# A change to a kernel

A Trainium2 kernel in raw Bass for eight cores. Each change is traced through the code before it is run; then its result is given, and at the end why.

## The inputs

From the reference program:

~~~python
kernel_name = 'mk_sandwich_d1_jaxref_2048_fbd073'
def setup_inputs(seed: int = 0):
    np.random.seed(seed)
    _w = jnp.asarray
    def _L0_attn_setup():
        import jax, jax.numpy as jnp
        import numpy as np
        D_INNER = 2048
        D_STATE = 16
        key = jax.random.key(seed)
        k1, k2 = jax.random.split(key)
        B, L = (4, 2048)
        x = jax.random.normal(k1, (B, L, D_INNER), dtype=jnp.float32)
        A_init = jnp.arange(1, D_STATE + 1, dtype=jnp.float32)
        A_log = jnp.log(jnp.broadcast_to(A_init[None, :], (D_INNER, D_STATE)))
        D = jnp.ones((D_INNER,), dtype=jnp.float32)
        fan_in = D_INNER
        bound = 1.0 / np.sqrt(fan_in)
        W_xproj = jax.random.uniform(k2, (D_INNER + 2 * D_STATE, D_INNER), minval=-bound, maxval=bound, dtype=jnp.float32)
        return {'x': x, 'A_log': A_log, 'D': D, 'W_xproj': W_xproj}
    _L0_attn_in = _L0_attn_setup()
    def _L0_ffn_setup():
        import jax, jax.numpy as jnp
        import numpy as np
        EPS_LN = 1e-05
        EPS_ACT = 1e-05
        EPS_W = 1e-08
        def _layer_norm(x):
            mu = jnp.mean(x, axis=-1, keepdims=True)
            xc = x - mu
            var = jnp.mean(xc * xc, axis=-1, keepdims=True)
            return xc * jax.lax.rsqrt(var + EPS_LN)
        def _activation_quant(x):
            scale = 127.0 / jnp.clip(jnp.max(jnp.abs(x), axis=-1, keepdims=True), EPS_ACT)
            return jnp.clip(jnp.round(x * scale), -128, 127) / scale
        def _weight_quant(w):
            scale = jnp.clip(jnp.mean(jnp.abs(w)), EPS_W)
            return jnp.clip(jnp.round(w / scale), -1, 1) * scale
        def _bitlinear(x, w, b):
            xn = _layer_norm(x)
            xq = _activation_quant(xn)
            wq = _weight_quant(w)
            return jnp.einsum('bsd,fd->bsf', xq, wq) + b
        key = jax.random.key(seed)
        k1, k2, k3, k4, k5 = jax.random.split(key, 5)
        d_model, d_ff = (2048, 8192)
        B, S = (4, 2048)
        x = jax.random.normal(k1, (B, S, d_model), dtype=jnp.float32)
        lim1 = 1.0 / np.sqrt(d_model)
        lim2 = 1.0 / np.sqrt(d_ff)
        w1 = jax.random.uniform(k2, (d_ff, d_model), jnp.float32, -lim1, lim1)
        b1 = jax.random.uniform(k3, (d_ff,), jnp.float32, -lim1, lim1)
        w2 = jax.random.uniform(k4, (d_model, d_ff), jnp.float32, -lim2, lim2)
        b2 = jax.random.uniform(k5, (d_model,), jnp.float32, -lim2, lim2)
        return {'x': x, 'w1': w1, 'b1': b1, 'w2': w2, 'b2': b2}
    _L0_ffn_in = _L0_ffn_setup()
    _d = {
        "L0_attn_x": _L0_attn_in["x"],
        "L0_attn_A_log": _L0_attn_in["A_log"],
        "L0_attn_D": _L0_attn_in["D"],
        "L0_attn_W_xproj": _L0_attn_in["W_xproj"],
        "L0_ffn_w1": _L0_ffn_in["w1"],
        "L0_ffn_b1": _L0_ffn_in["b1"],
        "L0_ffn_w2": _L0_ffn_in["w2"],
        "L0_ffn_b2": _L0_ffn_in["b2"],
    }
    _x0 = _d["L0_attn_x"]
    _d["L0_attn_x"] = jax.random.normal(jax.random.fold_in(jax.random.key(seed), 1), (8, 2048, 2048), dtype=_x0.dtype)
    del _x0
    return _d
~~~

## The kernel

This version passes the check below. Parts that the changes do not touch are left out, as marked.

~~~python
import contextlib
import numpy as np
import concourse.bass as bass
import concourse.mybir as mybir
from concourse.bass_utils import run_bass_kernel_spmd
F32 = mybir.dt.float32
BF16 = mybir.dt.bfloat16
FP8 = mybir.dt.float8e4
AF = mybir.ActivationFunctionType
ALU = mybir.AluOpType
AX = mybir.AxisListType
T = 2048
D = 2048
NST = 16
FF = 8192
TC = 256
NCH = T // TC
NTB = T // 128
ND = D // 128
NK = NCH * ND
# ... lines 21 to 28 left out
NPE = 4
NPC = 6
NGU = (NST - NPE) // 2
# ... lines 32 to 49 left out
def build_nc():
# ... lines 51 to 56 left out
    app_h = dram("app", [128, ND * NST], kind="ExternalInput")
# ... lines 58 to 68 left out
    bc_h = dram("bc_s", [NCH, 2 * NST * TC])
# ... lines 70 to 91 left out
    epsc = sb("epsc", 128, 1)
# ... lines 93 to 105 left out
    eps2c = sb("eps2c", 128, 1)
    base = place["at"]
    ps = [nc.alloc_psum_tensor(f"pb{i}", [128, 512], F32)[:, :] for i in range(8)]
    tbank = [ps[6].bitcast(BF16), ps[7].bitcast(BF16)]
# ... lines 110 to 112 left out
    wxt = [sb(f"wxt{i}", 128, ND * 128) for i in range(2)]
    xlt = [xlt0, sb("xlt1", 128, ND * TC)]
    bbf = sb("bbf", 128, (NST - NPE) * TC)
    diag = sb("diag", 128, 2 * NPE * 128)
    place["at"] = max(place["at"], xq1_at + NTB * D * 2)
    h0_at = place["at"]
    hbf0 = sb("hbf0", 128, NST * TC)
    c_at = place["at"]
    cbf = sb("cbf", 128, NST * TC)
    u_at = place["at"]
    ub = sb("ub", 128, (NST - NPE) * TC)
    asb = [sb(f"asb{i}", 128, 2 * TC) for i in range(NPE // 2)]
# ... lines 125 to 127 left out
    dtb = [sb(f"dtb{i}", 128, TC) for i in range(2)]
    h1_at = place["at"]
    hbf = [hbf0, sb("hbf1", 128, NST * TC)]
# ... lines 131 to 135 left out
    dxt = [sb(f"dxt{i}", 128, TC) for i in range(2)]
    dxx = [sb(f"dxx{i}", 128, TC) for i in range(2)]
    wxbc = sb("wxbcT", 128, ND * 32)
    app = sb("appT", 128, ND * NST)
    hst = sb("hst", 128, ND * NST)
    ws_at = place["at"]
    ws = [sb(f"wsl{i}", 128, WS) for i in range(2)]
    wq = [sb(f"wq{i}", 128, WS, FP8) for i in range(2)]
    dxq = [sb(f"dxq{i}", 128, TC) for i in range(2)]
    bcb = sb("bcb", 32, TC)
    ysd = sb("ysd", 128, TC)
# ... lines 147 to 156 stand in the diff
    w1s = [sbat(f"w1s{i}", 128, ND * 512, FP8, w1_at[i]) for i in range(3)]
    gp = [sbat(f"gp{i}", 128, 1024, F32, ws_at + 8192 + 4096 * i) for i in range(3)]
    xq2 = [sbat(f"xq2_{i}", 128, 1024, BF16, u_at + 8192 + 2048 * i) for i in range(2)]
    wqs = [sbat(f"wqs{i}", 128, W2S, FP8, u_at + 8192 + W2S * i) for i in range(4)]
    b1b = [sbat(f"b1b{i}", 128, 512, F32, sp_at + 2048 * i) for i in range(2)]
    hb = [sbat(f"hb{i}", 128, 512, F32, c_at + 2048 * i) for i in range(3)]
    gb = [sbat(f"gb{i}", 128, 512, F32, c_at + 6144 + 2048 * i) for i in range(4)]
    gbn = sbat("gbn", 128, NTB * NFS * 6, F32, ws_at)
    gmx = sbat("gmx", 128, NTB * NFS, F32, ws_at + 6144)
# ... lines 166 to 195 left out
    s_me = sem("misc_ev")
    s_wxl = [sem(f"wxt_in{i}") for i in range(2)]
    s_xp = sem("xproj")
    s_ab = sem("sp_abs")
    s_se = sem("sp_exp")
    s_sp = sem("sp_ln")
    s_dt = sem("dt_out")
# ... lines 203 to 206 left out
    s_cl = [sem(f"c_in{i}") for i in range(2)]
    s_a = sem("a_exp")
    s_u = sem("u_out")
    s_uq = sem("u_pe")
    s_dT = sem("dx_tr")
    s_de = sem("dx_tr_ev")
# ... lines 213 to 215 left out
    s_hc = sem("hc_out")
    s_hp = sem("h_end_pool")
    s_hcp = sem("hc_out_pool")
# ... lines 219 to 253 left out
    order = [("x", 0, g) for g in range(8)] + [("bc", 0), ("bt", 0)]
    for c in range(NCH):
        if c == 2:
            order.append(("w", 0))
        if c >= 1:
            order += [("q", 2 * c - 2, h) for h in range(2)]
            order += [("q", 2 * c - 1, h) for h in range(2)]
        if c + 1 < NCH:
            order += [("x", c + 1, g) for g in range(8)] + [("bc", c + 1), ("bt", c + 1)]
# ... lines 263 to 268 stand in the diff
    slices += [("round", 0, i) for i in range(NW)] + [("sum", 1, i) for i in range(4, NW)]
    first_of = {}
    at = 0
    for k in range(NK):
# ... lines 273 to 278 stand in the diff
        return w2_h[i // 16, :, (i % 16) * WS:(i % 16 + 1) * WS]
    nmr_order = [("x", 0)]
    for c in range(NCH):
        if c >= 1:
            nmr_order.append(("y", c - 1))
        if c + 1 < NCH:
            nmr_order.append(("x", c + 1))
    nmr_order.append(("y", NCH - 1))
    nmr_at = {key: i + 1 for i, key in enumerate(nmr_order)}
    late = (NTB - 2, NTB - 1)
    ff = [(fs, tb) for fs in range(2) for tb in range(NTB - 2)]
    ff += [(fs, tb) for fs in range(2) for tb in late]
# ... lines 291 to 304 left out
    def sp_wxt(e, k):
        if k >= 2:
            e.wait_ge(s_xp, k - 1)
        e.dma_start(out=wxt[k % 2], in_=wxpt_h[k % ND, :, :]).then_inc(s_wxl[k % 2], 16)
# ... lines 309 to 312 left out
    def sp_bc_store(e, c):
        evicted(e, ("bc", c))
        e.dma_start(out=bc_h[c, :].rearrange("(n t) -> n t", n=32),
                    in_=bcb[0:32, :]).then_inc(s_bcs, 16)
    def sp_b_loads(e, c):
        e.wait_ge(s_bcs, 16 * (c + 1))
        for g in range(NGU):
            if c >= 1:
                e.wait_ge(s_u, NGU * (c * ND - 1) + g + 1)
            at = (NPE + 2 * g) * TC
# ... lines 323 to 339 stand in the diff
    def sp_xq_store(e, tb):
        evicted(e, ("q", tb, 1))
        e.dma_start(out=xq1_h[tb, :, :], in_=xqs).then_inc(s_xst, 16)
    def sp_ssm(e):
        sp_tokens(e, 0)
        e.dma_start(out=wxbc, in_=wxbc_h[:, :]).then_inc(s_wxb, 16)
        sp_wxt(e, 0)
        sp_wxt(e, 1)
        sp_weight(e, 0)
# ... lines 349 to 362 stand in the diff
            if dh == 5 and c >= 1:
                sp_xq_store(e, 2 * c - 2)
            if dh == 5 and c + 1 < NCH:
                if c >= 1:
                    e.wait_ge(s_xq, 2 * c)
                else:
                    e.wait_ge(s_mt, misc[("x", 0, 7)] + 1)
                sp_tokens(e, c + 1)
            if dh == 6 and c >= 1:
                sp_xq_store(e, 2 * c - 1)
            if dh == 12:
                if c + 1 < NCH:
                    e.wait_ge(s_mt, misc[("x", c + 1, 7)] + 1)
                else:
                    e.wait_ge(s_xq, 2 * c)
                sp_tokens(e, c)
            for n in range(first_of[k], first_of[k + 1]):
                if slices[n][0] == "round":
                    sp_weight_store(e, n)
            for n in range(first_of[k] + 2, min(first_of[k + 1] + 2, first_of[NK])):
# ... lines 383 to 389 stand in the diff
                    in_=xq1_h[4 * q:4 * q + n, :, :].rearrange("b p d -> p b d")
                    ).then_inc(s_x1l[q], 16)
    def sp_w1(e, fs):
        e.dma_start(out=w1s[fs % 3], in_=wq1_h[fs, :, :]).then_inc(s_w1l[fs % 3], 16)
    def sp_b1(e, fs):
        e.dma_start(out=b1b[fs % 2], in_=b1_h[fs * 512:(fs + 1) * 512]
                    .partition_broadcast(128)).then_inc(s_b1[fs % 2], 16)
    def sp_first(e):
        e.wait_ge(s_xst, 16 * (NTB - 2))
        e.wait_ge(s_xp, NK)
        sp_xq1(e, 0, 4)
        sp_xq1(e, 1, 4)
        e.wait_ge(s_dtx, NK)
        e.wait_ge(s_dxx, NK)
        sp_xq1(e, 2, 4)
        e.wait_ge(s_u, NGU * NK)
# ... lines 406 to 408 left out
        e.wait_ge(s_ys, NK - 1)
        sp_w1(e, 1)
        sp_w1(e, 2)
        e.wait_ge(s_a, NST * NK)
        for fs in range(2):
            sp_b1(e, fs)
        e.wait_ge(s_sc, NST * NK)
# ... lines 416 to 442 left out
    def sp_ffn(e):
        for i, (fs, tb) in enumerate(ff):
# ... lines 445 to 447 left out
                if i == 8:
                    for t in late:
                        sp_r1_store(e, t)
                if i == 2 * NTB - 4:
                    e.wait_ge(s_wo, first_of[NK])
# ... lines 453 to 478 left out
        e.dma_start(out=b2b, in_=b2_h[:].partition_broadcast(128)).then_inc(s_b2, 16)
# ... lines 480 to 490 left out
    def rstd_of(e, k, lo, n, eps):
        e.wait_ge(s_var, k + 1)
        e.activation(out=lnv[:, lo:lo + n], in_=vag[:, 2 * lo + 1:2 * (lo + n):2], func=AF.Ln,
                     bias=eps[:, 0:1]).then_inc(s_lv, 1)
        e.wait_ge(s_lv, k + 1)
        e.activation(out=rpw[:, lo:lo + n], in_=lnv[:, lo:lo + n], func=AF.Exp,
                     scale=halfn[:, 0:1]).then_inc(s_pow, 1)
    def act_slice(e, n, step):
        kind, m, i = slices[n]
        if kind == "sum":
            e.wait_ge(s_wl[n % 2], 16 * (n // 2 + 1))
            e.activation(out=ws[n % 2], in_=ws[n % 2], func=AF.Abs,
                         accum_out=wsum[:, m * NW + i:m * NW + i + 1]).then_inc(s_wo, 1)
        elif step == 0:
            e.wait_ge(s_wl[n % 2], 16 * (n // 2 + 1))
            if i == 0:
                e.wait_ge(s_wi, 1)
            e.activation(out=ws[n % 2], in_=ws[n % 2], func=AF.Identity,
                         scale=winv[:, 0:1], bias=magp[:, 0:1]).then_inc(s_wv, 1)
        else:
            e.wait_ge(s_wv, i + 1)
            if i >= 2:
                e.wait_ge(s_wst[i % 2], 16 * (i // 2))
            e.activation(out=wq[i % 2], in_=ws[n % 2], func=AF.Sign, bias=magn[:, 0:1],
# ... lines 515 to 521 stand in the diff
            tt, q = divmod(g, 4)
            if c >= 2 and g == 0:
                e.wait_ge(s_dtx, ND * (c - 1))
                e.wait_ge(s_dxx, ND * (c - 1))
                e.wait_ge(s_xp, ND * (c - 1))
            dst = xlt[c % 2].rearrange("p (a t) -> p a t", t=TC)
            e.activation(out=dst[:, 4 * q:4 * q + 4, tt * 128:(tt + 1) * 128],
                         in_=src.rearrange("p (a t) -> p a t", t=128),
                         func=AF.Copy).then_inc(s_me, 1)
        elif key[0] == "bc":
            c = key[1]
            if c >= 1:
                e.wait_ge(s_bcs, 16 * c)
                e.wait_ge(s_mt, misc[("bt", c - 1)] + 1)
            e.activation(out=bcb[0:32, :], in_=src[0:32, 0:TC], func=AF.Copy).then_inc(s_me, 1)
        elif key[0] == "bt":
            c = key[1]
            if c >= 1:
                e.wait_ge(s_dg, c)
            e.activation(out=bts.rearrange("p (b n) -> p b n", b=2),
                         in_=src[:, 0:64].rearrange("p (b n) -> p b n", b=2)[:, :, 0:NPE],
                         func=AF.Copy).then_inc(s_me, 1)
        elif key[0] == "q":
            _, tb, h = key
            if h == 0 and tb >= 1 and tb not in late:
                e.wait_ge(s_xst, 16 * tb)
            if tb in late:
                dst = xq1t[:, tb * D + h * 1024:tb * D + (h + 1) * 1024]
            else:
                dst = xqs[:, h * 1024:(h + 1) * 1024]
            e.activation(out=dst, in_=src.bitcast(BF16), func=AF.Copy).then_inc(s_me, 1)
        else:
            m = key[1]
            e.activation(out=wtot[:, m:m + 1], in_=src[:, 0:1], func=AF.Copy).then_inc(s_me, 1)
# ... lines 556 to 562 stand in the diff
            dst = ysd.rearrange("p (t d) -> p t d", t=2)
        else:
            dst = ybf.rearrange("p (t d) -> p t d", t=2)[:, :, dh * 128:(dh + 1) * 128]
        e.activation(out=dst, in_=y_ps.rearrange("p (t d) -> p t d", t=2),
                     func=AF.Copy).then_inc(s_ye, 1)
    def act_y_first(e, c):
        e.wait_ge(s_r1, 2 * c)
        e.wait_ge(s_ye, ND * c + 1)
        e.activation(out=ybf.rearrange("p (t d) -> p t d", t=2)[:, :, 0:128],
                     in_=ysd.rearrange("p (t d) -> p t d", t=2), func=AF.Copy).then_inc(s_yc, 1)
    def act_softplus(e, k, step):
        sp_ = spt[k % 2]
        if step == 0:
# ... lines 576 to 582 stand in the diff
        else:
            e.wait_ge(s_se, k + 1)
            e.activation(out=sp_, in_=sp_, func=AF.Ln, bias=1.0).then_inc(s_sp, 1)
    def act_decay(e, k, n):
        g = 16 * k + n
        dh = k % ND
        if n == 0:
            e.wait_ge(s_dt, k + 1)
        if n < NPE:
            dst = asb[n // 2][:, (n % 2) * TC:(n % 2 + 1) * TC]
            if k >= 1 and n % 2 == 0:
                e.wait_ge(s_sc, g - 14)
        else:
            dst = a_ps[g % 8]
            if g >= 8 and n % 2 == 0:
                e.wait_ge(s_sc, g - 6)
        e.activation(out=dst, in_=dtb[k % 2], func=AF.Exp,
                     scale=app[:, dh * NST + n:dh * NST + n + 1]).then_inc(s_a, 1)
    def act_dx_evict(e, k):
# ... lines 602 to 608 stand in the diff
            e.wait_ge(s_ys, k - 1)
        e.activation(out=dxx[k % 2], in_=xlt[c % 2][:, dh * TC:(dh + 1) * TC],
                     func=AF.Identity, scale=dpp[:, dh:dh + 1]).then_inc(s_dxx, 1)
    def act_rest(e, k):
        c, dh = divmod(k, ND)
        if dh == 1 and c >= 1:
            act_norm_y(e, c - 1)
# ... lines 616 to 638 stand in the diff
            e.activation(out=tok[tt], in_=tok[tt], func=AF.Identity, scale=rpw[:, tt:tt + 1],
                         bias=nmr[:, tt:tt + 1]).then_inc(s_xap, 1)
    def act_round(e, tb):
        tk = tok[tb % 2]
        e.wait_ge(s_qa, tb + 1)
        e.activation(out=tk, in_=tk, func=AF.Identity, scale=sst[:, 5:6],
                     bias=magp[:, 0:1]).then_inc(s_qr, 1)
        if tb >= 1:
# ... lines 647 to 649 left out
    def act_ssm(e):
        kr = 0
        e.wait_ge(s_app, 16)
        e.activation(out=app, in_=app, func=AF.Exp).then_inc(s_ea, 1)
        e.wait_ge(s_const, 5)
        rstd_of(e, kr, 0, 2, epsc)
        kr += 1
        act_norm_x(e, 0)
        for g in range(8):
# ... lines 659 to 688 stand in the diff
            if k + 1 < NK:
                act_dxx(e, k + 1)
# ... lines 691 to 702 stand in the diff
        act_y(e, NK - 1)
        act_evict(e, ("w", 1))
        rstd_of(e, kr, 0, 2, epsc)
        act_norm_y(e, NCH - 1)
        return kr + 1
    def act_norm_y(e, c):
        e.wait_ge(s_nmr, nmr_at[("y", c)])
        for tt in range(2):
# ... lines 711 to 713 left out
    def act_v2(e, j):
# ... lines 715 to 718 left out
        if dq < 2:
            dst = w2s[dq][:, (j % 32) * W2S:(j % 32 + 1) * W2S]
        else:
            dst = wqs[j % 4]
# ... lines 723 to 725 left out
        e.activation(out=dst, in_=gp[j % 3], func=AF.Sign, bias=magn[:, 0:1],
                     saturate=False).then_inc(s_v2s, 1)
    def act_t2(e, tile, k):
# ... lines 729 to 738 left out
        e.activation(out=xq2t[tile % 2][:, k * 1024:(k + 1) * 1024], in_=tbank[g % 2],
                     func=AF.Copy).then_inc(s_x2e, 1)
    def act_ffn(e, kr):
        for i in range(NG1):
# ... lines 743 to 749 left out
            if i == 6:
                rstd_of(e, kr, 0, 2, eps2c)
                kr += 1
            if i == 12:
                act_round(e, late[0])
            if i == 17:
                act_evict(e, ("q", late[0], 0))
                act_evict(e, ("q", late[0], 1))
            if i == 18:
                act_round(e, late[1])
            if i == 24:
                act_evict(e, ("q", late[1], 0))
                act_evict(e, ("q", late[1], 1))
            if v2_at(i) is not None:
                act_v2(e, v2_at(i))
            if i - (NG1 - NTB) == 1:
                rstd_of(e, kr, 0, 1, epsc)
            if 4 <= i - (NG1 - NTB) < 12:
                act_t2(e, 0, i - (NG1 - NTB) - 4)
        rstd_of(e, kr + 1, 1, NTB - 1, epsc)
        for tile in range(NTB):
# ... lines 771 to 773 left out
            rstd_of(e, kr + 2 + tile, tile, 1, epsc)
    def act(e):
        kr = act_ssm(e)
        act_ffn(e, kr)
    def dve(e):
# ... lines 779 to 783 left out
        def stats2(src0, src1):
            ch.settle()
            for t, src in enumerate((src0, src1)):
                for i in range(4):
                    ch.mark(e.bn_stats(bnst[:, 24 * t + 6 * i:24 * t + 6 * (i + 1)],
                                       src[:, 512 * i:512 * (i + 1)]))
# ... lines 790 to 805 left out
        def weight_sum(m):
            e.wait_ge(s_wo, NW if m == 0 else first_of[NK])
            e.reduce_sum(sst[:, 6 + m:7 + m], wsum[:, m * NW:(m + 1) * NW],
                         AX.X).then_inc(s_wr, 1)
        def weight_scale(m):
            evicted(e, ("w", m))
# ... lines 812 to 815 left out
        def norm_x(c, part):
            if part == 0:
# ... lines 818 to 826 left out
        def finish_y(c, part):
            if part == 0:
                e.wait_ge(s_ye, ND * (c + 1))
                stats2(ybf[:, 0:D], ybf[:, D:2 * D])
            elif part == 1:
                for tt in range(2):
                    yt = ybf[:, tt * D:(tt + 1) * D]
                    e.wait_ge(s_yn, 2 * c + tt + 1)
                    e.wait_ge(s_tl[tt], 16 * min(2 * c + 3, 2 * NCH))
                    e.tensor_add(tok[tt], yt, tok[tt]).then_inc(s_r1, 1)
            elif part == 2:
                e.wait_ge(s_r1, 2 * c + 2)
                stats2(tok[0], tok[1])
            else:
                tt = part - 3
# ... lines 842 to 848 left out
                if tb >= 1:
                    e.wait_ge(s_qr, tb)
                scales(sst[:, 4:5], rpw[:, tt:tt + 1], 1, 0, LN2, sst[:, 5:6],
                       dq1[:, tb:tb + 1], gtm)
                if tb in late:
                    put(e.tensor_scalar(out=dq1[:, tb:tb + 1], in0=dq1[:, tb:tb + 1],
                                        scalar1=wsc[:, 0:1], scalar2=None, op0=ALU.mult))
                e.engine_nop().then_inc(s_qa, 1)
# ... lines 857 to 865 stand in the diff
            if c >= 1:
                e.wait_ge(s_uq, NPE // 2 * c * ND)
            e.tensor_mul(diag.rearrange("p (n t) -> p n t", n=2 * NPE),
                         bts.unsqueeze(2).to_broadcast([128, 2 * NPE, 128]),
                         ident.unsqueeze(1).to_broadcast([128, 2 * NPE, 128])).then_inc(s_dg, 1)
        def ssm():
            norm_x(0, 0)
            norm_x(0, 1)
# ... lines 874 to 879 stand in the diff
                    finish_y(c - 1, 0)
                if dh == 2 and c >= 1:
                    finish_y(c - 1, 2)
                if dh == 7 and c + 1 < NCH:
                    norm_x(c + 1, 0)
                if k == 2 * ND:
                    weight_sum(0)
                if k == 2 * ND + 2:
# ... lines 888 to 890 left out
                    e.wait_ge(s_ys, k - 1)
                if c >= 1:
                    e.wait_ge(s_hs, k - ND + 1)
                    e.wait_ge(s_hp, k - ND + 1)
                for n in range(NST):
                    g = 16 * k + n
                    if n % 2 == 0:
                        if n < NPE:
# ... lines 899 to 905 stand in the diff
                    else:
                        decay = a_ps[g % 8]
                        gain = ub[:, (n - NPE) * TC:(n - NPE + 1) * TC]
                    e.tensor_tensor_scan(
# ... lines 910 to 917 stand in the diff
                        neg_mean()
                    if n == 12 and dh == 7 and c + 1 < NCH:
                        norm_x(c + 1, 1)
                e.wait_ge(s_sc, 16 * (k + 1))
                e.tensor_copy(hst[:, dh * NST + NPC:(dh + 1) * NST],
                              h[:, (NPC + 1) * TC - 1:NST * TC:TC]).then_inc(s_hs, 1)
                if dh == 0:
                    e.wait_ge(s_cl[1], 16 * (c + 1))
                e.wait_ge(s_hs, k + 1)
                e.tensor_mul(h[:, NPC * TC:NST * TC], h[:, NPC * TC:NST * TC],
                             cbf[:, NPC * TC:NST * TC]).then_inc(s_hc, 1)
# ... lines 929 to 934 left out
                if k == NK - 4:
# ... lines 936 to 939 left out
            finish_y(NCH - 1, 0)
# ... lines 941 to 964 left out
        def g_scales(lo, n):
            e.wait_ge(s_pow, vr.n)
            scales(gam[:, lo:lo + n], rpw[:, lo:lo + n], n, 1, 1.0, qa2[:, lo:lo + n],
                   dq2[:, lo:lo + n], gtm)
            put(e.tensor_copy(mn2[:, lo:lo + n], vag[:, 2 * lo:2 * (lo + n):2]))
# ... lines 970 to 981 left out
        def ffn1():
            for i, (fs, tb) in enumerate(ff):
                if i == 1:
                    neg_mean()
                if i == 5:
                    finish_y(NCH - 1, 1)
                if i == 7:
                    finish_y(NCH - 1, 2)
                if i == 13:
                    finish_y(NCH - 1, 3)
                if i == 19:
                    finish_y(NCH - 1, 4)
# ... lines 994 to 998 left out
                e.scalar_tensor_tensor(out=hb[i % 3], in0=ps[i % 4], scalar=dq1[:, tb:tb + 1],
# ... lines 1000 to 1013 left out
        def ffn2():
            for tile in range(NTB):
                for dq in range(NDQ):
# ... lines 1017 to 1022 left out
                    e.scalar_tensor_tensor(out=yb[:, dq * 512:(dq + 1) * 512], in0=ps[dq],
# ... lines 1024 to 1039 left out
        e.memset(epsc, EPS).then_inc(s_const, 1)
# ... lines 1041 to 1043 left out
        e.memset(eps2c, EPS2).then_inc(s_const, 1)
# ... lines 1045 to 1050 left out
    def pool_dx(e, k):
        c, dh = divmod(k, ND)
        e.wait_ge(s_dt, k + 1)
        if k >= 2:
            e.wait_ge(s_u, NGU * (k - 1))
            e.wait_ge(s_dT, k - 1)
        e.tensor_mul(dxt[k % 2], dtb[k % 2],
                     xlt[c % 2][:, dh * TC:(dh + 1) * TC]).then_inc(s_dtx, 1)
    def pool_u(e, k, g):
        c, dh = divmod(k, ND)
        if dh == 0:
            e.wait_ge(s_bl[g], 16 * (c + 1))
        if k >= 1:
            e.wait_ge(s_sc, 16 * (k - 1) + NPE + 2 * g + 2)
        if g == 0:
            e.wait_ge(s_dtx, k + 1)
        e.tensor_mul(ub[:, 2 * g * TC:2 * (g + 1) * TC].rearrange("p (n t) -> p n t", n=2),
                     dxt[k % 2].unsqueeze(1).to_broadcast([128, 2, TC]),
                     bbf[:, 2 * g * TC:2 * (g + 1) * TC]
                     .rearrange("p (n t) -> p n t", n=2)).then_inc(s_u, 1)
    def pool_hc(e, k):
        c, dh = divmod(k, ND)
        h = hbf[k % 2]
        e.wait_ge(s_sc, 16 * k + NPC)
        e.tensor_copy(hst[:, dh * NST:dh * NST + NPC],
                      h[:, TC - 1:NPC * TC:TC]).then_inc(s_hp, 1)
        if dh == 0:
            e.wait_ge(s_cl[0], 16 * (c + 1))
        e.wait_ge(s_hp, k + 1)
        e.tensor_mul(h[:, 0:NPC * TC], h[:, 0:NPC * TC], cbf[:, 0:NPC * TC]).then_inc(s_hcp, 1)
    def pool(e):
# ... lines 1082 to 1094 stand in the diff
        for tile in range(NTB):
            if tile >= 1:
                e.wait_ge(s_os, 16 * tile)
            e.dma_start(out=res, in_=r1_h[tile, :, :]).then_inc(s_rl, 16)
            e.wait_ge(s_o, tile + 1)
            e.dma_start(out=out_h[tile * 128:(tile + 1) * 128, :], in_=res).then_inc(s_os, 16)
# ... lines 1101 to 1109 stand in the diff
            e.wait_ge(s_xap, 2 * c + tt + 1)
            for j in range(4):
                dc = 4 * q + j
                mm = e.matmul(dst[:, j * 128:(j + 1) * 128],
                              tok[tt][:, dc * 128:(dc + 1) * 128], ident[:, :],
                              start=True, stop=True, is_transpose=True)
        elif key[0] == "bt":
            c = key[1]
            evicted(e, ("bc", c))
            for tb in range(2):
                mm = e.matmul(dst[:, tb * 32:(tb + 1) * 32], bcb[0:32, tb * 128:(tb + 1) * 128],
                              ident[0:32, 0:32], start=True, stop=True, is_transpose=True)
        elif key[0] == "q":
            _, tb, h = key
            e.wait_ge(s_xq, tb + 1)
            for j in range(8):
                dc = h * 8 + j
                mm = e.matmul(dst.bitcast(BF16)[:, j * 128:(j + 1) * 128],
                              xqb[:, dc * 128:(dc + 1) * 128], identb[:, :],
                              start=True, stop=True, is_transpose=True)
        else:
            m = key[1]
            e.wait_ge(s_wr, m + 1)
            mm = e.matmul(dst[:, 0:1], ones[:, :], sst[:, 6 + m:7 + m], start=True, stop=True)
# ... lines 1134 to 1143 stand in the diff
                          xlt[c % 2][:, dc * TC:(dc + 1) * TC],
                          start=(dc == 0), stop=(dc == ND - 1))
        if half == 1:
# ... lines 1147 to 1156 stand in the diff
        c, dh = divmod(k, ND)
        e.wait_ge(s_de, k + 1)
        if dh == 0:
            e.wait_ge(s_dg, c + 1)
        for j in range(NPE // 2):
            if k >= 1:
                e.wait_ge(s_sc, 16 * (k - 1) + 2 * j + 10)
            dst = ps[j].rearrange("p (n t) -> p n t", n=2)
            for tb in range(2):
                at = (tb * NPE + 2 * j) * 128
                mm = e.matmul(dst[:, :, tb * 128:(tb + 1) * 128],
                              dxq[k % 2][:, tb * 128:(tb + 1) * 128],
# ... lines 1169 to 1186 stand in the diff
        e.wait_ge(s_hc, k + 1)
# ... lines 1188 to 1194 stand in the diff
                e.matmul(dst, h[:, n * TC + tt * 128:n * TC + (tt + 1) * 128], ident[:, :],
                         start=(n == 0), stop=False, is_transpose=True)
            mm = e.matmul(dst, dxx[k % 2][:, tt * 128:(tt + 1) * 128], ident[:, :],
                          start=False, stop=True, is_transpose=True)
        mm.then_inc(s_ys, 1)
    def pe_ssm(e):
        for g in range(8):
            pe_misc(e, ("x", 0, g))
        e.wait_ge(s_wxb, 16)
# ... lines 1204 to 1238 stand in the diff
        pe_misc(e, ("w", 1))
    def pe_t2(e, tile, k):
        g = tile * 8 + k
        e.wait_ge(s_xq2, g + 1)
        if g >= 2:
            e.wait_ge(s_x2e, g - 1)
        for j in range(8):
            mm = e.matmul(tbank[g % 2][:, j * 128:(j + 1) * 128],
                          xq2[g % 2][:, j * 128:(j + 1) * 128], identb[:, :],
                          start=True, stop=True, is_transpose=True)
        mm.then_inc(s_t2, 1)
    def pe_ffn(e):
        for i, (fs, tb) in enumerate(ff):
                if i == 18:
                    pe_misc(e, ("q", late[0], 0))
                    pe_misc(e, ("q", late[0], 1))
                if i == 25:
                    pe_misc(e, ("q", late[1], 0))
                    pe_misc(e, ("q", late[1], 1))
                if tb == 0:
                    e.wait_ge(s_w1l[fs % 3], 16 * (fs // 3 + 1))
                if fs == 0 and tb in late:
                    evicted(e, ("q", tb, 1))
                elif fs == 0 and tb % 4 == 0:
# ... lines 1263 to 1265 left out
                for dc in range(ND):
                    mm = e.matmul(ps[i % 4],
                                  xq1t[:, tb * D + dc * 128:tb * D + (dc + 1) * 128],
                                  w1s[fs % 3][:, dc * 512:(dc + 1) * 512],
                                  start=(dc == 0), stop=(dc == ND - 1))
                mm.then_inc(s_m1, 1)
                if fs == NFS - 1 and 4 <= tb < 12:
                    pe_t2(e, 0, tb - 4)
        for tile in range(NTB):
            for dq in range(NDQ):
# ... lines 1276 to 1283 left out
                for fc in range(NFC):
                    if dq == 0 and fc % 8 == 0:
                        e.wait_ge(s_x2e, tile * 8 + fc // 8 + 1)
                    mm = e.matmul(ps[dq], xq2t[tile % 2][:, fc * 128:(fc + 1) * 128],
                                  w2s[dq][:, fc * 512:(fc + 1) * 512],
                                  start=(fc == 0), stop=(fc == NFC - 1))
                    if fc == NFC - 1:
                        mm.then_inc(s_m2, 1)
# ... lines 1292 to 1307 left out
def _host_prep(L0_attn_A_log, L0_attn_D, L0_attn_W_xproj, L0_ffn_w1, L0_ffn_w2):
# ... lines 1309 to 1315 left out
    return {
# ... lines 1317 to 1320 left out
        "app": np.ascontiguousarray(
            alog.reshape(ND, 128, NST).transpose(1, 0, 2).reshape(128, ND * NST)),
# ... lines 1323 to 1341 left out
~~~

## The check

Each version is built for the chip and then run in the instruction-level simulator with its race detector on. The run must end, and the outputs must be finite and agree with the reference within bounds. A version can fail by a data race, a semaphore race, a deadlock, NaN or inf, wrong values, a read of memory that it has not written, or a refusal by the build. The simulator fills memory that was never written with NaN and refuses most reads of bytes that still belong to an earlier tile.

## Change 1, to the kernel above

~~~diff
--- before.py
+++ after.py
@@ -147,10 +147,9 @@
     bts = sb("bts", 128, 2 * NPE)
     dpp = sb("dppT", 128, ND)
     a_ps = [ps[i // 2][:, (i % 2) * TC:(i % 2 + 1) * TC] for i in range(8)]
-    x_ps = ps[4][:, 0:TC]
+    x_ps = [ps[4][:, 0:TC], ps[6][:, 0:TC]]
+    d_ps = [ps[4][:, TC:2 * TC], ps[6][:, TC:2 * TC]]
     y_ps = ps[5][:, 0:TC]
-    d_ps = ps[5][:, TC:2 * TC]
-    m_ps = [ps[6], ps[7]]
     w2_at = [h1_at, y_at, xq1_at, xq1_at + 32768]
     xq1t = sbat("xq1t", 128, NTB * D, BF16, xq1_at)
     w1_at = [u_at, h0_at, h0_at + 8192]
@@ -263,6 +262,8 @@
     order.append(("w", 1))
     order += [("q", NTB - 2, h) for h in range(2)] + [("q", NTB - 1, h) for h in range(2)]
     misc = {key: i for i, key in enumerate(order)}
+    def m_ps(key):
+        return ps[6] if key in (("q", NTB - 2, 0), ("q", NTB - 1, 0)) else ps[7]
     def evicted(e, key):
         e.wait_ge(s_me, misc[key] + 1)
     slices = [("sum", 0, i) for i in range(NW)] + [("sum", 1, i) for i in range(4)]
@@ -273,6 +274,14 @@
         first_of[k] = at
         at += 1 if slices[at][0] == "round" else 2
     first_of[NK] = at
+    a_order = [(0, n) for n in range(8)]
+    for k in range(NK):
+        for n in range(8, NST, 2):
+            a_order += [(k, n), (k, n + 1)]
+            if n - 8 < NPE:
+                a_order += [(k + 1, n - 8), (k + 1, n - 7)]
+        a_order += [(k + 1, n) for n in range(NPE, 8)]
+    a_at = {kn: i + 1 for i, kn in enumerate(a_order)}
     def w_src(m, i):
         if m == 0:
             return w1_h[i // 4, :, (i % 4) * WS:(i % 4 + 1) * WS]
@@ -323,17 +332,18 @@
             e.dma_start(out=bbf[:, 2 * g * TC:2 * (g + 1) * TC],
                         in_=bc_h[c, at:at + 2 * TC].partition_broadcast(128)
                         ).then_inc(s_bl[g], 16)
-    def sp_c_loads(e, c):
-        if c >= 1:
-            e.wait_ge(s_hcp, c * ND)
-        e.dma_start(out=cbf[:, 0:NPC * TC],
-                    in_=bc_h[c, 4096:4096 + NPC * TC].partition_broadcast(128)
-                    ).then_inc(s_cl[0], 16)
-        if c >= 1:
-            e.wait_ge(s_hc, c * ND)
-        e.dma_start(out=cbf[:, NPC * TC:NST * TC],
-                    in_=bc_h[c, 4096 + NPC * TC:8192].partition_broadcast(128)
-                    ).then_inc(s_cl[1], 16)
+    def sp_c_load(e, c, part):
+        if part == 0:
+            if c >= 1:
+                e.wait_ge(s_hcp, c * ND)
+            lo, hi = 0, NPC * TC
+        else:
+            if c >= 1:
+                e.wait_ge(s_hc, c * ND)
+            lo, hi = NPC * TC, NST * TC
+        e.dma_start(out=cbf[:, lo:hi],
+                    in_=bc_h[c, 4096 + lo:4096 + hi].partition_broadcast(128)
+                    ).then_inc(s_cl[part], 16)
     def sp_r1_store(e, tb):
         e.wait_ge(s_r1, tb + 1)
         e.dma_start(out=r1_h[tb, :, :], in_=tok[tb % 2]).then_inc(s_rst[tb % 2], 16)
@@ -349,14 +359,15 @@
         sp_weight(e, 1)
         sp_bc_store(e, 0)
         sp_b_loads(e, 0)
-        sp_c_loads(e, 0)
+        sp_c_load(e, 0, 0)
+        sp_c_load(e, 0, 1)
         sp_wxt(e, 2)
         for k in range(NK):
             c, dh = divmod(k, ND)
-            if dh == 0 and c >= 1:
-                sp_c_loads(e, c)
             if k + 3 < NK:
                 sp_wxt(e, k + 3)
+            if dh == 0 and c >= 1:
+                sp_c_load(e, c, 1)
             if dh == 2 and c >= 1:
                 sp_r1_store(e, 2 * c - 2)
                 sp_r1_store(e, 2 * c - 1)
@@ -383,7 +394,9 @@
                 sp_weight(e, n)
             if dh == 14 and c + 1 < NCH:
                 sp_bc_store(e, c + 1)
+            if dh == 15 and c + 1 < NCH:
                 sp_b_loads(e, c + 1)
+                sp_c_load(e, c + 1, 0)
         sp_first(e)
     def sp_xq1(e, q, n):
         e.dma_start(out=xq1t.rearrange("p (b d) -> p b d", b=NTB)[:, 4 * q:4 * q + n, :],
@@ -515,7 +528,7 @@
                          saturate=False).then_inc(s_wo, 1)
     def act_evict(e, key):
         i = misc[key]
-        src = m_ps[i % 2]
+        src = m_ps(key)
         e.wait_ge(s_mt, i + 1)
         if key[0] == "x":
             _, c, g = key
@@ -556,7 +569,6 @@
     def act_y(e, k):
         c, dh = divmod(k, ND)
         e.wait_ge(s_ys, k + 1)
-        e.wait_ge(s_dT, min(k + 3, NK))
         if dh == 0 and c >= 1:
             if c >= 2:
                 e.wait_ge(s_yc, c - 1)
@@ -576,7 +588,7 @@
             e.wait_ge(s_xp, k + 1)
             if k >= 2:
                 e.wait_ge(s_dt, k - 1)
-            e.activation(out=sp_, in_=x_ps, func=AF.Abs).then_inc(s_ab, 1)
+            e.activation(out=sp_, in_=x_ps[k % 2], func=AF.Abs).then_inc(s_ab, 1)
         elif step == 1:
             e.wait_ge(s_ab, k + 1)
             e.activation(out=sp_, in_=sp_, func=AF.Exp, scale=-1.0).then_inc(s_se, 1)
@@ -602,7 +614,7 @@
         e.wait_ge(s_dT, k + 1)
         if k >= 2:
             e.wait_ge(s_uq, NPE // 2 * (k - 1))
-        e.activation(out=dxq[k % 2], in_=d_ps, func=AF.Copy).then_inc(s_de, 1)
+        e.activation(out=dxq[k % 2], in_=d_ps[k % 2], func=AF.Copy).then_inc(s_de, 1)
     def act_dxx(e, k):
         c, dh = divmod(k, ND)
         if k >= 2:
@@ -616,23 +628,26 @@
         if dh == 3 and c >= 1:
             act_round(e, 2 * c - 2)
         if dh == 4 and c >= 1:
-            act_evict(e, ("q", 2 * c - 2, 0))
             act_evict(e, ("q", 2 * c - 2, 1))
             act_round(e, 2 * c - 1)
         if dh == 5 and c >= 1:
-            act_evict(e, ("q", 2 * c - 1, 0))
             act_evict(e, ("q", 2 * c - 1, 1))
         if dh == 7 and c + 1 < NCH:
             act_norm_x(e, c + 1)
         if k == 2 * ND:
             act_evict(e, ("w", 0))
         if 8 <= dh <= 11 and c + 1 < NCH:
-            act_evict(e, ("x", c + 1, 2 * (dh - 8)))
             act_evict(e, ("x", c + 1, 2 * (dh - 8) + 1))
         if dh == 13 and c + 1 < NCH:
             act_evict(e, ("bc", c + 1))
         if dh == 14 and c + 1 < NCH:
             act_evict(e, ("bt", c + 1))
+    def act_early(e, k):
+        c, dh = divmod(k, ND)
+        if dh in (4, 5) and c >= 1:
+            act_evict(e, ("q", 2 * c - 6 + dh, 0))
+        if 8 <= dh <= 11 and c + 1 < NCH:
+            act_evict(e, ("x", c + 1, 2 * (dh - 8)))
     def act_norm_x(e, c):
         e.wait_ge(s_nmr, nmr_at[("x", c)])
         for tt in range(2):
@@ -659,30 +674,35 @@
             act_evict(e, ("x", 0, g))
         act_evict(e, ("bc", 0))
         act_evict(e, ("bt", 0))
-        for step in range(3):
-            act_softplus(e, 0, step)
+        for k in range(2):
+            for step in range(3):
+                act_softplus(e, k, step)
         e.wait_ge(s_an, 1)
         e.wait_ge(s_dpp, 16)
         for n in range(8):
             act_decay(e, 0, n)
         act_dx_evict(e, 0)
         act_dxx(e, 0)
-        for step in range(3):
-            act_softplus(e, 1, step)
         for k in range(NK):
             c, dh = divmod(k, ND)
             first, end = first_of[k], first_of[k + 1]
-            for n in range(8, NST):
+            if k + 1 < NK:
+                act_dx_evict(e, k + 1)
+            for n in range(8, NST, 2):
                 act_decay(e, k, n)
+                act_decay(e, k, n + 1)
+                if n < 14 and k + 2 < NK:
+                    act_softplus(e, k + 2, (n - 8) // 2)
+                if n - 8 < NPE and k + 1 < NK:
+                    act_decay(e, k + 1, n - 8)
+                    act_decay(e, k + 1, n - 7)
+                if n == 10:
+                    act_early(e, k)
+                if n == 10 and (dh in (1, 2) and c >= 1 or dh == 7 and c + 1 < NCH):
+                    rstd_of(e, kr, 0, 2, epsc if dh != 2 else eps2c)
+                    kr += 1
                 if n == 12 and dh == 2 and c >= 1:
                     act_y_first(e, c)
-                if n == 11 and (dh in (1, 2) and c >= 1 or dh == 7 and c + 1 < NCH):
-                    rstd_of(e, kr, 0, 2, epsc if dh != 2 else eps2c)
-                    kr += 1
-            if k + 1 < NK:
-                act_dx_evict(e, k + 1)
-                for n in range(NPE):
-                    act_decay(e, k + 1, n)
             if k >= 1:
                 act_y(e, k - 1)
             act_rest(e, k)
@@ -691,12 +711,9 @@
             heavy = c >= 1 and dh in (1, 3, 4) or dh == 7
             if not heavy:
                 act_slice(e, first, 0)
-            for step in range(3):
-                if k + 2 < NK:
-                    act_softplus(e, k + 2, step)
-                if k + 1 < NK and step < 2:
-                    act_decay(e, k + 1, NPE + 2 * step)
-                    act_decay(e, k + 1, NPE + 2 * step + 1)
+            if k + 1 < NK:
+                for n in range(NPE, 8):
+                    act_decay(e, k + 1, n)
             if heavy:
                 act_slice(e, first, 0)
             act_slice(e, end - 1, 1)
@@ -857,9 +874,9 @@
         def step_size(k):
             e.wait_ge(s_sp, k + 1)
             if k >= 2:
-                e.wait_ge(s_a, 16 * (k - 1))
+                e.wait_ge(s_a, a_at[(k - 2, NST - 1)])
                 e.wait_ge(s_dtx, k - 1)
-            e.scalar_tensor_tensor(out=dtb[k % 2], in0=x_ps, scalar=0.0,
+            e.scalar_tensor_tensor(out=dtb[k % 2], in0=x_ps[k % 2], scalar=0.0,
                                    in1=spt[k % 2], op0=ALU.max, op1=ALU.add).then_inc(s_dt, 1)
         def b_diag(c):
             evicted(e, ("bt", c))
@@ -874,6 +891,7 @@
             e.wait_ge(s_ident, 16)
             b_diag(0)
             step_size(0)
+            step_size(1)
             for k in range(NK):
                 c, dh = divmod(k, ND)
                 if dh == 1 and c >= 1:
@@ -899,7 +917,7 @@
                             e.wait_ge(s_uq, NPE // 2 * k + n // 2 + 1)
                         else:
                             e.wait_ge(s_u, NGU * k + (n - NPE) // 2 + 1)
-                        e.wait_ge(s_a, g + 2)
+                        e.wait_ge(s_a, a_at[(k, n + 1)])
                     if n < NPE:
                         decay = asb[n // 2][:, (n % 2) * TC:(n % 2 + 1) * TC]
                         gain = a_ps[g % 8]
@@ -910,8 +928,8 @@
                         out=h[:, n * TC:(n + 1) * TC], data0=decay, data1=gain,
                         initial=hst[:, dh * NST + n:dh * NST + n + 1],
                         op0=ALU.mult, op1=ALU.add).then_inc(s_sc, 1)
-                    if n == 1 and k + 1 < NK:
-                        step_size(k + 1)
+                    if n == 13 and k + 2 < NK:
+                        step_size(k + 2)
                     if n == 8 and dh == 15 and c + 1 < NCH:
                         b_diag(c + 1)
                     if n == 12 and dh == 1 and c >= 1:
@@ -1082,13 +1100,14 @@
         pool_dx(e, 0)
         for g in range(NGU):
             pool_u(e, 0, g)
+        pool_dx(e, 1)
         for k in range(NK):
-            if k + 1 < NK:
-                pool_dx(e, k + 1)
             pool_hc(e, k)
             if k + 1 < NK:
                 for g in range(NGU):
                     if g == 2:
+                        if k + 2 < NK:
+                            pool_dx(e, k + 2)
                         e.wait_ge(s_hc, k + 1)
                     pool_u(e, k + 1, g)
         e.wait_ge(s_gx, NG1)
@@ -1101,9 +1120,11 @@
         e.wait_ge(s_os, 16 * NTB)
     def pe_misc(e, key):
         i = misc[key]
-        dst = m_ps[i % 2]
-        if i >= 2:
+        dst = m_ps(key)
+        if key[0] == "q" and key[1] in late:
             e.wait_ge(s_me, i - 1)
+        elif i >= 1:
+            e.wait_ge(s_me, i)
         if key[0] == "x":
             _, c, g = key
             tt, q = divmod(g, 4)
@@ -1134,10 +1155,10 @@
         mm.then_inc(s_mt, 1)
     def pe_bc(e, c, half):
         i = misc[("bc", c)]
-        dst = m_ps[i % 2]
+        dst = m_ps(("bc", c))
         if half == 0:
-            if i >= 2:
-                e.wait_ge(s_me, i - 1)
+            if i >= 1:
+                e.wait_ge(s_me, i)
             evicted(e, ("x", c, 7))
         for dc in range(8 * half, 8 * half + 8):
             mm = e.matmul(dst[0:32, 0:TC], wxbc[:, dc * 32:(dc + 1) * 32],
@@ -1147,10 +1168,8 @@
             mm.then_inc(s_mt, 1)
     def pe_dx(e, k):
         e.wait_ge(s_dtx, k + 1)
-        if k >= 1:
-            e.wait_ge(s_de, k)
         for tb in range(2):
-            mm = e.matmul(d_ps[:, tb * 128:(tb + 1) * 128], dxt[k % 2][:, tb * 128:(tb + 1) * 128],
+            mm = e.matmul(d_ps[k % 2][:, tb * 128:(tb + 1) * 128], dxt[k % 2][:, tb * 128:(tb + 1) * 128],
                           ident[:, :], start=True, stop=True, is_transpose=True)
         mm.then_inc(s_dT, 1)
     def pe_u(e, k):
@@ -1169,18 +1188,20 @@
                               diag[:, at:at + 256].rearrange("p (n t) -> p n t", n=2),
                               start=True, stop=True)
             mm.then_inc(s_uq, 1)
-    def pe_xproj(e, k):
+    def pe_xproj(e, k, half):
         c, dh = divmod(k, ND)
-        e.wait_ge(s_wxl[k % 2], 16 * (k // 2 + 1))
-        if k >= 1:
-            e.wait_ge(s_dt, k)
-        if dh == 0:
-            evicted(e, ("x", c, 7))
-        for dc in range(ND):
-            mm = e.matmul(x_ps, wxt[k % 2][:, dc * 128:(dc + 1) * 128],
+        if half == 0:
+            e.wait_ge(s_wxl[k % 2], 16 * (k // 2 + 1))
+            if k >= 2:
+                e.wait_ge(s_de, k - 1)
+            if dh == 0:
+                evicted(e, ("x", c, 7))
+        for dc in range(8 * half, 8 * half + 8):
+            mm = e.matmul(x_ps[k % 2], wxt[k % 2][:, dc * 128:(dc + 1) * 128],
                           xlt[c % 2][:, dc * TC:(dc + 1) * TC],
                           start=(dc == 0), stop=(dc == ND - 1))
-        mm.then_inc(s_xp, 1)
+        if half == 1:
+            mm.then_inc(s_xp, 1)
     def pe_ysum(e, k):
         h = hbf[k % 2]
         e.wait_ge(s_hcp, k + 1)
@@ -1188,7 +1209,6 @@
         e.wait_ge(s_dxx, k + 1)
         if k >= 1:
             e.wait_ge(s_ye, k)
-        e.wait_ge(s_de, min(k + 2, NK))
         for tt in range(2):
             dst = y_ps[:, tt * 128:(tt + 1) * 128]
             for n in range(NST):
@@ -1204,35 +1224,37 @@
         pe_bc(e, 0, 0)
         pe_bc(e, 0, 1)
         pe_misc(e, ("bt", 0))
-        pe_xproj(e, 0)
-        pe_xproj(e, 1)
+        for k in range(2):
+            pe_xproj(e, k, 0)
+            pe_xproj(e, k, 1)
         pe_dx(e, 0)
         pe_u(e, 0)
         for k in range(NK):
             c, dh = divmod(k, ND)
-            if k >= 1:
-                pe_ysum(e, k - 1)
+            if k + 2 < NK:
+                pe_xproj(e, k + 2, 0)
             if k + 1 < NK:
                 pe_dx(e, k + 1)
+            if k + 2 < NK:
+                pe_xproj(e, k + 2, 1)
             if k == 2 * ND:
                 pe_misc(e, ("w", 0))
-            if dh == 4 and c >= 1:
-                pe_misc(e, ("q", 2 * c - 2, 0))
-                pe_misc(e, ("q", 2 * c - 2, 1))
-            if dh == 5 and c >= 1:
-                pe_misc(e, ("q", 2 * c - 1, 0))
-                pe_misc(e, ("q", 2 * c - 1, 1))
+            if dh in (4, 5) and c >= 1:
+                pe_misc(e, ("q", 2 * c - 6 + dh, 0))
             if 8 <= dh <= 11 and c + 1 < NCH:
                 pe_misc(e, ("x", c + 1, 2 * (dh - 8)))
-                pe_misc(e, ("x", c + 1, 2 * (dh - 8) + 1))
             if dh == 12 and c + 1 < NCH:
                 pe_bc(e, c + 1, 0)
             if dh == 13 and c + 1 < NCH:
                 pe_bc(e, c + 1, 1)
             if dh == 14 and c + 1 < NCH:
                 pe_misc(e, ("bt", c + 1))
-            if k + 2 < NK:
-                pe_xproj(e, k + 2)
+            if k >= 1:
+                pe_ysum(e, k - 1)
+            if dh in (4, 5) and c >= 1:
+                pe_misc(e, ("q", 2 * c - 6 + dh, 1))
+            if 8 <= dh <= 11 and c + 1 < NCH:
+                pe_misc(e, ("x", c + 1, 2 * (dh - 8) + 1))
             if k + 1 < NK:
                 pe_u(e, k + 1)
         pe_ysum(e, NK - 1)
~~~

### Trace

1. Hunks in order.
- PSUM map: `x_ps` and `d_ps` become pairs in ps[4]/ps[6], `y_ps` is alone in ps[5]. New `m_ps(key)` gives ps[7], or ps[6] for two late keys.
- `a_order`/`a_at`: a table of `s_a` values per (k, n).
- SP: `sp_c_loads` is split in two; part 0 and the B loads move to dh 15.
- ACT: Abs and `act_dx_evict` index by k % 2; `act_y` loses its `s_dT` wait; `act_early` is new; the decay order is interleaved, with softplus(k+2) between pairs.
- DVE: `step_size` uses `a_at` and runs two ahead, at n == 13; the scan wait becomes `a_at[(k, n + 1)]`.
- Pool: `pool_dx` runs two ahead.
- PE: misc waits for the previous eviction; `pe_dx` loses its `s_de` wait, xproj is split in halves and waits on `s_de`, `pe_ysum` loses its `s_de` wait and moves later.

2. ps[4]/ps[6] sharing. Does the removed `s_de` wait in `pe_dx` expose a collision? For one bank: xproj(k) raises `s_xp`, Abs waits for it, `step_size(k)` waits `s_sp` k+1, `pool_dx(k)` waits `s_dt` k+1, `pe_dx(k)` waits `s_dtx` k+1, and `act_dx_evict(k)` waits `s_dT` k+1. The next writer, xproj(k+2), does `e.wait_ge(s_de, k - 1)`, which is k+1 in terms of the old index. Each access to the bank follows the previous one, as the Trainium skill's PSUM page demands by bank and quadrant. `pe_dx(k+1)` sits between the halves of xproj(k+2) but lies in the other bank, so its start flag cannot clear the open group's bits.

3. ps[5]. Removed: the `s_dT` wait in `act_y` and the `s_de` wait in `pe_ysum`. Both guarded `d_ps` in that bank, which has moved. What remains is `s_ye` k before ysum(k) and `s_ys` k+1 before the read; these alternate.

4. ps[7]. For ordinary keys `e.wait_ge(s_me, i)` means that all earlier misc items are evicted. For ("q", 14, 0), index i, the wait is i-1, so ("w", 1) may still be in ps[7], but this key writes ps[6]; the last ps[6] reader, `act_dx_evict(127)`, is covered by `pe_u(127)` waiting `s_de` 128. ("q", 14, 1) then waits until w is evicted. The late pairs are ordered.

5. Does the new misc order lock PE and ACT? At dh 8 PE does x g=0, ysum(k-1), then x g=1, which needs g=0 evicted. ACT evicts g=0 in `act_early` after n=10, before `act_y(k-1)`, and g=1 in `act_rest`. At dh 4, q(2c-2, 0) needs `act_round` from dh 3. Indices: 2c-6+4 = 2c-2, 2c-6+5 = 2c-1. No cycle here.

6. Lookahead. `step_size(k+2)` at DVE n = 13 needs softplus(k+2), issued by ACT around n = 8, 10, 12 of iteration k; that needs xproj(k+2), which stands behind `pe_dx(k+1)`; that needs `pool_dx(k+1)`, issued in Pool iteration k-1 from `step_size(k+1)` of DVE iteration k-1. The chain descends. `dtb[k % 2]` is rewritten only after `s_a` reaches `a_at[(k, 15)]` and `s_dtx` reaches k+1. Decay (k, 14) needs `s_sc` ≥ 16k+8, already past. It holds for middle k.

7. SP loads. `sp_c_load(c+1, 0)` waits `s_hcp` 16(c+1), so the Pool readers of the low part of `cbf` are done; part 1 waits `s_hc`. `sp_wxt(k+3)` precedes both in each iteration. Nothing blocks there.

8. `a_at` against the actual increments, first trips. ACT emits (0,0..7): values 1 to 8. Iteration 0: (0,8),(0,9) = 9, 10; (1,0),(1,1) = 11, 12; (0,10),(0,11) = 13, 14; (1,2),(1,3) = 15, 16; (0,12..15) = 17 to 20; (1,4..7) = 21 to 24. The ACT loop does the same: pair n, then `act_decay(e, k + 1, n - 8)` for n = 8 and 10, and 4..7 after `act_rest`. The table agrees, and a middle k adds 16 in both.

9. The last trip, k = 127 (NK = 8·16 = 128). Does the table stop where the instructions stop? ACT guards its look-ahead: `if n - 8 < NPE and k + 1 < NK:` and `if k + 1 < NK:` for 4..7. The table's lines have no such guard: `if n - 8 < NPE: a_order += [(k + 1, n - 8), (k + 1, n - 7)]` also runs for k = 127 and inserts (128, 0), (128, 1), (128, 2), (128, 3) among the entries of k = 127.

10. Values there. Entries before iteration 127: 8 + 127·16 = 2040. Then (127,8) = 2041, (127,9) = 2042, phantom 2043 and 2044, (127,10) = 2045, (127,11) = 2046, phantom 2047 and 2048, (127,12) = 2049, (127,13) = 2050, (127,15) = 2052. ACT really emits only eight more decays: 2040 + 8 = 2048. This matches `e.wait_ge(s_a, NST * NK)` = 2048 in `sp_first`, and `act_decay` is the only printed incrementer.

11. DVE in iteration 127: n = 8 waits 2042, met. n = 10 waits 2046, met once decays up to 13 are issued (decay 12 needs only scans through n = 5). n = 12 executes `e.wait_ge(s_a, a_at[(k, n + 1)])` with 2050. The semaphore ends at 2048, so the wait is never satisfied. `step_size` at k+2 is guarded, so the (127, 15) entry is not used.

12. Consequence. DVE stops before scan 12 of the last iteration; `s_hc` never reaches 128, `pe_ysum(127)` waits on it, `act_y(127)` waits on `s_ys`, and the FFN never starts. Nothing else raises `s_a`. Earlier iterations showed no unordered access in steps 2 to 7. The forecast is a hang, certain on every schedule, at the last SSM iteration, from the unguarded entries of the table.

Verdict before the run: it deadlocks (chance of passing: 3 in 100).

### Result

The version deadlocked.

~~~text
DeadlockException: Deadlock detected!
simulate(): machine quiescent with 5 timeline(s) still parked — deadlock:
  Core 0: DVE is stuck at I-16581 (EventSemaphore, just before kernel.py:927): a_exp (Sem145) is 2048 and must be >= 2050. Everything found on this core that adds to it has run; ACT I-8451 (Activation, kernel.py:611) is the last in program order.
  Core 0: PE is stuck at I-31924 (EventSemaphore, just before kernel.py:1215): hc_out (Sem153) is 127 and must be >= 128. DVE I-16591 (TensorTensor, kernel.py:945) would add 1, but comes 10 instructions after I-16581, where DVE is stuck.
  Core 0: PL is stuck at I-22589 (EventSemaphore, just before kernel.py:1117): g_stats (Sem194) is 0 and must be >= 256. DVE I-16623 (TensorReduce, kernel.py:966) would add 1, but comes 42 instructions after I-16581, where DVE is stuck; 255 more instructions would add to it.
  Core 0: SP is stuck at I-1176 (EventSemaphore, just before kernel.py:406): scan (Sem151) is 2044 and must be >= 2048. DVE I-16582 (TensorScalarPtr, kernel.py:927) would add 1, but comes 1 instruction after I-16581, where DVE is stuck; 3 more instructions would add to it.
  Core 0: ACT is stuck at I-8458 (EventSemaphore, just before kernel.py:578): y_sum (Sem160) is 127 and must be >= 128. PE I-31960 (Matmult, kernel.py:1217) would add 1, but comes 36 instructions after I-31924, where PE is stuck.
~~~

## Trying a fix

Steps 9 to 11 found it: `a_at[(127, 13)]` is the 2050 that DVE awaits on `a_exp`, which ends at 2048, and the other four stalls follow. The table should list only decays that ACT issues, so both look-ahead appends get ACT's `k + 1 < NK` guard.

~~~diff
--- before.py
+++ after.py
@@ -279,7 +279,8 @@
         for n in range(8, NST, 2):
             a_order += [(k, n), (k, n + 1)]
-            if n - 8 < NPE:
+            if n - 8 < NPE and k + 1 < NK:
                 a_order += [(k + 1, n - 8), (k + 1, n - 7)]
-        a_order += [(k + 1, n) for n in range(NPE, 8)]
+        if k + 1 < NK:
+            a_order += [(k + 1, n) for n in range(NPE, 8)]
     a_at = {kn: i + 1 for i, kn in enumerate(a_order)}
     def w_src(m, i):
~~~

In the last trip the entries become (127, 8) = 2041 up to (127, 15) = 2048, so the scan waits are 2042, 2044, 2046 and 2048, all reached. Earlier entries keep their values, and no instruction or buffer changes. The run already passed 127 trips. What remains unseen is the tail: `("w", 1)`, the late `q` tiles in ps[6] and ps[7], and FFN buffer reuse behind left-out waits. The printed waits order the late tiles, so a pass is expected. Chance of passing: 90 in 100.

The patched version passed the check.

The pass confirms that the guards remove the stall and that the tail after the last scans, the late tiles and the FFN, runs clean. The forecast leaned in part on left-out waits there. The patch cures the fault and gives up nothing of the change. The guard on entries 4 to 7 was not tested alone; nothing looks those keys up. The patched version was not run on a chip.

## Why change 1 failed

A wait above the total of all increments never ends; the code and the message give this rule. Before the change the target was `e.wait_ge(s_a, g + 2)`, which at k = 127, n = 14 asks for exactly the total that ACT emits. A chip would hang too (not run); the Trainium skill's page on hangs lists an unsatisfiable semaphore wait as a cause.

The trace in hindsight. The forecast was right. Steps 9 to 11 decided it.

One clause of step 11 is false: "so the (127, 15) entry is not used". The scan wait at n = 14 of iteration 127 looks it up through `a_at[(k, n + 1)]` and would ask for 2052, which is also above the total. DVE is stuck at n = 12 and never reaches that wait, so the forecast stands.

The first result settles that DVE ran through scan 11 of iteration 127. The patched version keeps every other hunk, so the bank sharing, the misc order and the look-ahead passed the check together.

To carry over. When a semaphore target comes from a table that replays another engine's issue order, compare every guard of the issuing loop with the table's loop on the last trip, and check the largest target looked up against the total number of increments.
